# A change to a kernel

A Trainium2 kernel in raw Bass. Each change is traced through the code before it is run; then its result is given, and at the end why.

## The inputs

From the reference program:

~~~python
kernel_name = 'mk_gnn_preln_d1_gnn_r8_7d2c9c'
~~~

The reference program's inputs, by name, type and shape:

~~~text
x: float32 [6250, 128]
src: int32 [100000]
dst: int32 [100000]
edge_type_8: int32 [100000]
node_type_8: int32 [6250]
L0_gnn_Wk: float32 [2, 8, 128, 128]
L0_gnn_Wq: float32 [2, 8, 128, 128]
L0_gnn_Wv: float32 [2, 8, 128, 128]
L0_gnn_Wa: float32 [2, 8, 128, 128]
L0_gnn_pri: float32 [2, 8, 8]
L0_gnn_Watt: float32 [2, 8, 8, 16, 16]
L0_gnn_Wmsg: float32 [2, 8, 8, 16, 16]
L0_gnn_skip: float32 [2, 8]
L0_gnn_ln_g: float32 [2, 128]
L0_gnn_ln_b: float32 [2, 128]
L0_gnn_Wff: float32 [128, 128]
L0_gnn_bff: float32 [128]
~~~

## The kernel

This version passes the check below. Parts that the changes do not touch are left out, as marked.

~~~python
import concourse.bass as bass
from concourse import mybir
from contextlib import ExitStack
F32 = mybir.dt.float32
BF16 = mybir.dt.bfloat16
I32 = mybir.dt.int32
ALU = mybir.AluOpType
ACT = mybir.ActivationFunctionType
AX = mybir.AxisListType
P = 128
N = 6250
E = 100000
D = 128
H = 8
HS = D // H
TN = 8
R = 8
L = 2
# ... lines 19 to 22 left out
G = 14
GH = G * H
B = 56
# ... lines 26 to 32 left out
BIG = 1e30
# ... lines 34 to 44 left out
def constants(nc, sb, sem, weights):
# ... lines 46 to 54 left out
    c["row"] = sb("row_iota", [P, P])
    c["before"] = sb("before", [P, P])
    c["ones"] = sb("ones", [P, P])
    c["tile_mask"] = sb("tile_mask", [GH, G])
    c["head_of_row"] = sb("head_of_row", [GH, H])
    c["head_of_feature"] = sb("head_of_feature", [H, D])
# ... lines 61 to 63 left out
    with nc.sbuf_tensor("iota_i", [P, P], I32) as iota_i, nc.Block() as block:
        @block.gpsimd
        def _(pool):
            g = nc.gpsimd
            g.memset(c["ones"][:, :], 1.0).then_inc(made, 1)
# ... lines 69 to 71 left out
            one = c["ones"]
            g.affine_select(out=c["ident"][:, :], in_=one[:, :], compare_op=ALU.is_equal, fill=0.0, base=0,
# ... lines 74 to 76 left out
            g.affine_select(out=c["head_of_feature"][:, :], in_=one[0:H, :], compare_op=ALU.is_ge, fill=0.0,
                            base=0, pattern=[[1, D]], channel_multiplier=-HS).then_inc(made, 1)
            g.affine_select(out=c["tile_mask"][:, :], in_=one[0:GH, 0:G], compare_op=ALU.is_ge, fill=0.0,
                            base=0, pattern=[[-H, G]], channel_multiplier=1).then_inc(made, 1)
# ... lines 81 to 83 left out
            g.affine_select(out=c["tile_mask"][:, :], in_=c["tile_mask"][:, :], compare_op=ALU.is_ge,
                            fill=0.0, base=H - 1, pattern=[[H, G]], channel_multiplier=-1).then_inc(made, 1)
        @block.vector
        def _(dve):
            dve.wait_ge(made, 9)
            nc.vector.tensor_copy(c["number"][:, :], c["number_i"][:, :]).then_inc(copied, 1)
            nc.vector.tensor_copy(c["row"][:, :], iota_i[:, :]).then_inc(copied, 1)
            nc.vector.tensor_copy(c["type_iota"][:, :], iota_i[:, 0:TN]).then_inc(copied, 1)
            nc.vector.tensor_reduce(c["head_of_row"][:, :],
                                    c["ident"][0:GH, 0:GH].rearrange("p (g h) -> p h g", h=H),
# ... lines 94 to 101 left out
def edge_lists(nc, c, sem, x, ntype, dst, src, etype, edge_dst, edge_key, unsorted, tab, scratch, weights):
# ... lines 103 to 106 left out
    with ExitStack() as st:
        sb = lambda n, sh, d=F32: st.enter_context(nc.sbuf_tensor(n, sh, d))
        pb = lambda n, sh: st.enter_context(nc.psum_tensor(n, sh, F32))
# ... lines 110 to 115 left out
        ends_, size, tiles_, upto, shift_ = (sb(f"l_{n}", [P, TN]) for n in ("ends", "size", "tiles", "upto", "shift"))
# ... lines 117 to 126 left out
        with nc.Block() as block:
            @block.sync
            def _(sp):
# ... lines 130 to 146 left out
                sp.dma_start(scratch["q"][0:NP, :].rearrange("(p t) d -> p t d", t=NT), blank_q[:, :, :].to_broadcast([P, NT, D])).then_inc(s["stored"], 16)
                sp.wait_ge(s["stored"], 64)
            @block.vector
            def _(dve):
# ... lines 151 to 156 left out
                def per_kind(a):
                    return a[:, :].rearrange("p (k o) -> p k o", o=1).to_broadcast([P, TN, NT])
# ... lines 159 to 169 left out
                then(v.tensor_copy(tab["row_b"][:, :], c["row"][:, :]))
# ... lines 171 to 177 left out
                then(v.tensor_tensor(one_of[:, :, :], kind_of[:, :].rearrange("p (o t) -> p o t", o=1).to_broadcast([P, TN, NT]),
                                     per_kind(c["type_iota"]), ALU.is_equal))
# ... lines 180 to 190 left out
                then(v.tensor_tensor_scan(upto[:, :], tiles_[:, :], tiles_[:, :], 0.0, ALU.add, ALU.max))
                then(v.tensor_tensor(shift_[:, :], upto[:, :], tiles_[:, :], ALU.subtract))
# ... lines 193 to 199 left out
                then(v.tensor_scalar(astray[:, :], kind_of[:, :], float(TN), AWAY, ALU.is_equal, ALU.mult))
# ... lines 201 to 206 left out
                then(v.tensor_tensor(tab["at_place"][:, :, :], tab["row_b"][:, :].rearrange("p (o e) -> p o e", o=1).to_broadcast([P, NT, P]),
                                     place_lo[:, :].rearrange("p (t o) -> p t o", o=1).to_broadcast([P, NT, P]), ALU.is_equal))
                then(v.tensor_tensor(tab["in_tile"][:, :, :], tab["row_b"][:, 0:TT].rearrange("p (o e) -> p o e", o=1).to_broadcast([P, NT, TT]),
                                     place_hi[:, :].rearrange("p (t o) -> p t o", o=1).to_broadcast([P, NT, TT]), ALU.is_equal))
                then(v.tensor_scalar(hi_of[:, :], c["row"][:, 0:NT], float(NOWHERE), None, ALU.subtract))
                then(v.tensor_scalar(lo_of[:, :], hi_of[:, :], 0.0, c["number"][:, 0:1], ALU.mult, ALU.add))
                for n, a in enumerate((hi_of, lo_of)):
                    then(v.tensor_tensor(numbers[:, :, n, :], tab["in_tile"][:, :, :],
                                         a[:, :].rearrange("p (t o) -> p t o", o=1).to_broadcast([P, NT, TT]), ALU.mult))
# ... lines 216 to 219 left out
                then(v.tensor_copy(tile_n[:, :], c["row"][:, 0:TT]))
                then(v.tensor_tensor(reached[:, :, :], tile_n[:, :].rearrange("p (t o) -> p t o", o=1).to_broadcast([P, TT, TN]),
                                     upto[:, :].rearrange("p (o k) -> p o k", o=1).to_broadcast([P, TT, TN]), ALU.is_ge))
# ... lines 223 to 225 left out
                then(v.tensor_tensor(tab["type"][:, :, :], kind[:, :].rearrange("p (t o) -> p t o", o=1).to_broadcast([P, TT, TN]),
                                     c["type_iota"][:, :].rearrange("p (o k) -> p o k", o=1).to_broadcast([P, TT, TN]), ALU.is_equal))
# ... lines 228 to 234 left out
            def _(pe):
# ... lines 236 to 241 left out
                t.matmul(ps_all[:, 0:TN * NT], c["ones"][:, :], kinds, start=True, stop=True).then_inc(s["pe"], 1)
# ... lines 243 to 251 left out
            def _(act):
                act.wait_ge(s["filled"], 7 + 2 * L)
                with nc.allow_non_contiguous_dma(reason="small weights, once"):
                    for l in range(L):
                        for i, name in enumerate(("Watt", "Wmsg")):
                            for hd in range(H):
# ... lines 258 to 260 left out
                        for hd in range(H):
                            nc.scalar.dma_start(c["pri"][l][hd * HS:(hd + 1) * HS, :],
                                                weights["pri"][l, hd:hd + 1, :].to_broadcast([HS, R])).then_inc(c["relations_in"], 16)
                        nc.scalar.dma_start(c["skip"][l][:, :], weights["skip"][l:l + 1, :].to_broadcast([P, TN])).then_inc(c["relations_in"], 16)
# ... lines 265 to 270 left out
def edge_sort(nc, c, sem, edge_dst, edge_key, unsorted, slots):
    s = Signals(sem, "sort")
    C1, C2 = 10, 6
    with ExitStack() as st:
        sb = lambda n, sh, d=F32: st.enter_context(nc.sbuf_tensor(f"s_{n}", sh, d))
        dst, key = sb("dst", [P, T], I32), sb("key", [P, T], I32)
        dstf, number = sb("dstf", [P, T]), sb("number", [P, T])
        after, diag, same = sb("after", [P, P]), sb("diag", [P, P]), sb("same", [P, P])
        zero, count, run = sb("zero", [P, NT]), sb("count", [P, NT]), sb("run", [P, NT])
        col, rank, total, held, place = (sb(n, [P, 1]) for n in ("col", "rank", "total", "held", "place"))
# ... lines 281 to 289 left out
        with nc.Block() as block:
# ... lines 291 to 303 left out
            def _(dve):
                v = nc.vector
                def chain(at):
# ... lines 307 to 313 left out
                with where_unsorted(dve):
                    then = chain(0)
                    then(v.memset(zero[:, :], 0.0))
                    then(v.tensor_tensor(after[:, :], c["ones"][:, :], c["before"][:, :], ALU.subtract))
# ... lines 318 to 320 left out
                    with dve.Fori(0, T) as t:
                        dve.wait_ge(s["go"], t * 3 + 1)
                        then = chain(t * C1 + 4)
# ... lines 324 to 327 left out
                        then(v.tensor_scalar(same[:, :], ps[:, :], col[:, 0:1], None, ALU.is_equal))
                        then(v.reduce_sum(total[:, :], same[:, :], axis=AX.X))
                        then(v.tensor_tensor(same[:, :], same[:, :], after[:, :], ALU.mult))
                        then(v.reduce_sum(rank[:, :], same[:, :], axis=AX.X))
# ... lines 332 to 334 left out
                        then(v.tensor_tensor(total[:, :], total[:, :], held[:, :], ALU.add), wait=False)
                    then = chain(4 + T * C1)
# ... lines 337 to 341 left out
                    with dve.Fori(0, T) as t:
                        dve.wait_ge(s["go"], (t + T) * 3 + 2)
                        then = chain(t * C2 + (4 + T * C1 + 3))
# ... lines 345 to 353 left out
            def _(pe):
                with where_unsorted(pe):
                    with pe.Fori(0, T) as t:
                        pe.wait_ge(s["dv"], t * C1 + 7)
                        nc.tensor.matmul(ps[:, :], c["ones"][:, :], diag[:, :], start=True, stop=True).then_inc(s["pe"], 1)
                    pe.wait_ge(s["dv"], 4 + T * C1 + 1)
                    nc.tensor.matmul(ps1[:, :], c["before"][:, :], run[:, NT - 1:NT], start=True, stop=True).then_inc(s["pe"], 1)
            @block.gpsimd
            def _(pool):
# ... lines 363 to 366 left out
                with where_unsorted(pool):
                    pool.wait_ge(s["slots"], 16)
                    ready()
                    with pool.Fori(0, T) as t:
# ... lines 371 to 375 left out
                        g.indirect_dma_start(out=slots[:, :], out_offset=at(idx), in_=total[:, :], in_offset=None).then_inc(s["put"], 16)
# ... lines 377 to 394 left out
def edge_tables(nc, c, sem, x, edge_dst, edge_key, tab, scratch):
    s = Signals(sem, "tables")
    with ExitStack() as st:
        sb = lambda n, sh, d=F32: st.enter_context(nc.sbuf_tensor(n, sh, d))
# ... lines 399 to 413 left out
        has, pre, tot, run, num, cf = (sb(f"e_{n}", [P, NT]) for n in ("has", "pre", "tot", "run", "num", "cf"))
# ... lines 415 to 427 left out
        with nc.Block() as block:
            @block.sync
            def _(sp):
# ... lines 431 to 439 left out
                sp.dma_start(scratch["new"].rearrange("(p w) -> p w", w=K7), new_f[:, :]).then_inc(s["stored"], 16)
# ... lines 441 to 447 left out
                for to, of in ((tab["new"], scratch["new"]), (tab["pass"], scratch["pas"])):
                    sp.dma_start(to[:, :], of.rearrange("(p w) -> p w", p=1).to_broadcast([H, T])).then_inc(s["rows_in"], 16)
                rank_d = scratch["rank16"][0:EP].rearrange("(b g o e) -> g o b e", g=G, e=P, o=1)
                for g in range(G):
                    sp.dma_start(tab["ranks"][g * H:(g + 1) * H, :, :], rank_d[g].to_broadcast([H, B, P])).then_inc(s["lrb_in"], 16)
# ... lines 453 to 460 left out
            def _(dve):
# ... lines 462 to 483 left out
                then(v.tensor_tensor(r3, c3, c3[:, :, 0:1].to_broadcast([Q, K7, P]), ALU.subtract))
                then(v.tensor_scalar(new_f[:, :], s3[:, :, 0], -BIG, None, ALU.mult))
                v.tensor_copy(rank_b[:, :], rank[:, :]).then_inc(s["rank16"], 1)
                did(v.scalar_tensor_tensor(out=pas_f[:, :], in0=r3[:, :, P - 1], scalar=-BIG, in1=new_f[:, :],
                                           op0=ALU.mult, op1=ALU.add))
                did(v.tensor_scalar(trash[:, :], c["row"][:, 0:TT], float(P), float(NP), ALU.mult, ALU.add))
                then(v.tensor_copy(row_of[:, :, :], c["row"][:, :].rearrange("p (r o) -> p r o", o=1).to_broadcast([P, P, G])))
# ... lines 491 to 496 left out
                def hots(b, u, i):
                    if i is not None:
                        dve.wait_ge(s["counted"], b - HOTS + 1)
                    v.tensor_tensor(hot_lo[u][:, :, :], row_of[:, :, :],
                                    lo_t[:, bass.ds(b * G, G)].rearrange("p (o g) -> p o g", o=1).to_broadcast([P, P, G]),
                                    ALU.is_equal).then_inc(s["hot"], 1)
                    v.tensor_tensor(hot_hi[u][:, :, :], row_of[:, 0:NT, :],
                                    hi_t[:, bass.ds(b * G, G)].rearrange("p (o g) -> p o g", o=1).to_broadcast([P, NT, G]),
                                    ALU.is_equal).then_inc(s["hot"], 1)
# ... lines 506 to 511 left out
                then(v.tensor_scalar(has[:, :], ps_h[:, :], 1.0, None, ALU.min))
# ... lines 513 to 523 left out
                then(v.tensor_tensor(pre[:, :], pre[:, :], has[:, :], ALU.mult))
# ... lines 525 to 530 left out
                for k, a in enumerate((slot_hi, slot_lo)):
                    v.tensor_tensor(slots[:, :, k, :], tab["in_tile"][:, :, :],
                                    a[:, :].rearrange("p (t o) -> p t o", o=1).to_broadcast([P, NT, TT]), ALU.mult).then_inc(s["slots"], 1)
# ... lines 534 to 543 left out
            def _(act):
                act.wait_ge(s["pe"], 3)
                nc.scalar.activation(tiles_of(lo_t[:, :]), ps_t[1][:, 0:K7, 0:Q], ACT.Copy).then_inc(s["lows"], 1)
                act.wait_ge(s["rank_ps"], 1)
                nc.scalar.activation(tiles_of(tab["rank"][:, :]), ps_t[1][:, 0:K7, 0:Q], ACT.Copy).then_inc(s["rank_t"], 1)
            @block.tensor
            def _(pe):
# ... lines 551 to 564 left out
                def count(b, u):
                    pe.wait_ge(s["hot"], b * 2 + 2)
# ... lines 567 to 574 left out
                t.matmul(ps_s[:, 64:64 + NT], c["before"][:, :], has[:, :], start=True, stop=True)
                t.matmul(ps_s[:, 128:128 + NT], c["ones"][:, :], has[:, :], start=True, stop=True).then_inc(s["pe"], 1)
# ... lines 577 to 596 left out
def node_stage(nc, c, s, own, spent, l, tab, scratch, acc, weights, out):
    first, last = l == 0, l == L
# ... lines 599 to 603 left out
    def count(signals, at, times):
        turns = len(signals)
        before = l if signals is not ag_in else l - 1
        return 16 * (before * len(range(at % turns, TT, turns)) + times)
    with ExitStack() as st:
        sb = lambda n, sh, d=F32: st.enter_context(nc.sbuf_tensor(f"n{l}_{n}", sh, d))
        pb = lambda n, sh: st.enter_context(nc.psum_tensor(f"n{l}_{n}", sh, F32))
# ... lines 611 to 616 left out
        if first:
            off = sb("off", [P, TT])
        xr = tab["x"] if first else sb("xr", [P, TT, D]) if last else None
        if not first:
# ... lines 621 to 646 left out
        with nc.Block(no_gpsimd_drain=True) as block:
            @block.sync
            def _(sp):
# ... lines 650 to 652 left out
                if not first:
# ... lines 654 to 658 left out
                if last:
                    load(gain_in[:, :], weights["ln_g"][l - 2:l - 1, :].to_broadcast([P, D]), s["w_small"])
                    load(shift_in[:, :], weights["ln_b"][l - 2:l - 1, :].to_broadcast([P, D]), s["w_small"])
                    load(bff[:, :], weights["bff"].rearrange("(o d) -> o d", o=1).to_broadcast([P, D]), s["w_small"])
# ... lines 663 to 665 left out
            def _(dve):
                v = nc.vector
                regs = [[dve.alloc_register(f"dve_kind{l}_{u}{k}") for k in range(4)] for u in range(3)]
                if not first:
# ... lines 670 to 674 left out
                    v.tensor_tensor(by_type[:, :, :], tab["type"][:, :, :],
                                    gates[:, :].rearrange("p (o t) -> p o t", o=1).to_broadcast([P, TT, TN]), ALU.mult).then_inc(s["by_type"], 1)
# ... lines 677 to 681 left out
                if not last:
                    dve.wait_ge(c["relations_in"], 16 * 3 * (H + 1) * L)
                    v.tensor_scalar(pri[:, :], pri[:, :], float(HS) ** -0.5, None, ALU.mult).then_inc(s["pri"], 1)
                    dve.wait_ge(s["pri"], 1)
                    v.tensor_tensor(bd[0][:, :, :], bd[0][:, :, :],
                                    pri[:, :].rearrange("p (r o) -> p r o", o=1).to_broadcast([P, R, 2 * HS]),
# ... lines 688 to 693 left out
                def weights_of(i):
                    k = kind(i, first)
# ... lines 696 to 722 left out
                def statistics(i):
                    u = i % 2
                    if not first:
# ... lines 726 to 728 left out
                    v.bn_stats(stats[u][:, :], xr[:, i, 0:D] if first else h[:, i, :]).then_inc(s["stats"], 1)
# ... lines 730 to 736 left out
                def inverses(k):
# ... lines 738 to 740 left out
                    if first:
# ... lines 742 to 748 left out
                def flags(k):
                    part = slice(k * B // 4, (k + 1) * B // 4)
                    of, ranks = tab["seam"][:, part, :], tab["ranks"][:, part, :]
# ... lines 752 to 754 left out
                    v.tensor_scalar(of[:, :, 1:P], of[:, :, 1:P], -BIG, None, ALU.mult).then_inc(s["flag_ends"], 1)
# ... lines 756 to 774 left out
                def step(i):
                    if last and real(i):
                        result(i)
                    if real(i + 10) and not first:
# ... lines 779 to 783 left out
                    if real(i + 8) and not first:
# ... lines 785 to 790 left out
                    if first and i in FLAG_STEPS:
                        flags(FLAG_STEPS.index(i))
                    if real(i + 8) and not first:
# ... lines 794 to 796 left out
                    if real(i + 3) and not first:
# ... lines 798 to 806 left out
            def _(act):
                a = nc.scalar
                if not first:
                    for k in range(1, GROUPS, 2):
                        n = min(ABOUT, NT - k * ABOUT)
                        act.wait_ge(s["sums_t"], k + 1)
                        a.activation(agg[:, k * ABOUT:k * ABOUT + n, :].rearrange("p g d -> p (g d)"), wide[:, k % 4, 0:n * D], ACT.Copy).then_inc(s["agg_a"], 1)
                    a.activation(gates[:, :], skip[:, :], ACT.Sigmoid).then_inc(s["gates"], 1)
                def sums_turned(i):
# ... lines 816 to 818 left out
                    a.activation(ag_t[i % 2][:, :], ps_ag[:, 0:P], ACT.Copy).then_inc(s["ag_t"], 1)
# ... lines 820 to 828 left out
                def normed(i):
                    act.wait_ge(s["off"], i // 4 + 1)
                    a.activation(h[:, i, :], xr[:, i, 0:D], ACT.Relu, bias=off[:, i:i + 1], scale=rstd[:, i:i + 1]).then_inc(s["norm"], 1)
                def rows_turned(i):
# ... lines 833 to 835 left out
                    if first:
                        ins = a.activation(ht[i % 2][:, :], ps_turn[:, 0:P], ACT.Copy)
                    else:
                        ins = a.activation(ht[i % 2][:, :], ps_turn[:, 0:P], ACT.Identity, bias=shift[:, 0:1], scale=gain[:, 0:1])
                    ins.then_inc(s["ht"], 1)
                def rows_out(i, q):
# ... lines 842 to 845 left out
                    a.activation(kv[i % KV][:, :, :, q * 32:(q + 1) * 32].rearrange("p r a f -> p a r f"),
                                 wide[:, q, :].rearrange("p (a r f) -> p a r f", a=2, r=R), ACT.Copy).then_inc(s["kv_a"], 1)
                def projected(i):
# ... lines 849 to 851 left out
                    a.activation(kv_t[i % 2][:, :, :], pairs(ps_out), ACT.Copy).then_inc(s["kv_t"], 1)
                def queries_out(i):
# ... lines 854 to 856 left out
                    a.activation(q_sb[i % NQ][:, :], ps_out[:, 2 * P:3 * P], ACT.Copy).then_inc(s["q_sb"], 1)
                def step(i):
# ... lines 859 to 868 left out
                    if real(i + 3) and first:
                        normed(i + 3)
                    if real(i + 9) and not first:
                        silu(i + 9)
                    if real(i + 10) and not first:
# ... lines 874 to 876 left out
            def _(pe):
                t = nc.tensor
                if not first:
# ... lines 880 to 912 left out
                def relate(i):
                    pe.wait_ge(s["kv_t"], i + 1)
                    if i == 0:
                        pe.wait_ge(s["built"], 1)
                        if not first:
# ... lines 918 to 933 left out
                def step(i):
# ... lines 935 to 938 left out
                    if real(i + 9) and not first:
# ... lines 940 to 942 left out
                    if real(i + 10) and not first:
# ... lines 944 to 948 left out
            def _(pool):
                g = nc.gpsimd
                at = lambda ap, i: bass.IndirectOffsetOnAxis(ap=ap[:, i:i + 1], axis=0)
                def gather(i):
                    if i == 0:
                        pool.wait_ge(s["agg_out"], 16 * GROUPS)
                    if i >= AG:
                        pool.wait_ge(s["ag_ps"], i - AG + 1)
                    g.indirect_dma_start(out=ag[i % AG][:, :], out_offset=None, in_=scratch["agg"][:, :], in_offset=at(tab["sum_row"], i)).then_inc(ag_in[i % AG], 16)
                def put_q(i):
                    pool.wait_ge(s["q_sb"], i + 1)
                    g.indirect_dma_start(out=scratch["q"][:, :], out_offset=at(tab["slot"], i), in_=q_sb[i % NQ][:, :], in_offset=None).then_inc(q_put[i % NQ], 16)
                def put_kv(i):
                    pool.wait_ge(s["kv_a"], 2 * i + 2)
                    pool.wait_ge(s["kv_v"], 2 * i + 2)
                    g.indirect_dma_start(out=scratch["kv"].rearrange("(n r) d -> n (r d)", r=R), out_offset=at(tab["id"], i),
                                         in_=kv[i % KV][:, :, :, :].rearrange("p r a d -> p (r a d)"), in_offset=None,
                                         bounds_check=N - 1, oob_is_err=False).then_inc(kv_put[i % KV], 16)
                def put_out(i):
                    pool.wait_ge(s["y"], i + 1)
                    g.indirect_dma_start(out=out[:, :], out_offset=at(tab["id"], i), in_=y[i % NQ][:, :], in_offset=None,
                                         bounds_check=N - 1, oob_is_err=False).then_inc(q_put[i % NQ], 16)
                if not first:
                    for i in range(AG - 1):
                        gather(i)
                def step(i):
                    if real(i + 9 + AG) and not first:
                        gather(i + 9 + AG)
                    if real(i):
                        if last:
                            put_out(i)
                        else:
                            put_kv(i)
                    if real(i + 1) and not last:
                        put_q(i + 1)
                over(step)
                for u in range(NQ):
                    pool.wait_ge(q_put[u], count(q_put, u, len(range(u, TT, NQ))))
                if not last:
                    for u in range(KV):
                        pool.wait_ge(kv_put[u], count(kv_put, u, len(range(u, TT, KV))))
FOUR = 4
BANKS = 3
EDGE_TILES = -(-E // P)
SIZES = (G,) * (B - 1) + (EDGE_TILES - (B - 1) * G,)
BATCHES = len(SIZES)
FIRST = tuple(sum(SIZES[:b]) for b in range(BATCHES + 1))
FOURS = tuple(tuple(range(g, min(g + FOUR, n)) for g in range(0, n, FOUR)) for n in SIZES)
GROUP = tuple(sum(len(fours) for fours in FOURS[:b]) for b in range(BATCHES + 1))
UNTIL = tuple(FIRST[b] + four[-1] + 1 for b in range(BATCHES) for four in FOURS[b])
def edge_stage(nc, c, s, rows_in, spent, l, tab, scratch, acc, weights):
    q_in = [s[f"q_in{u}"] for u in range(2)]
    ranks_in = [s[f"ranks_in{u}"] for u in range(2)]
    EARLY = 8
    with ExitStack() as st:
        sb = lambda n, sh, d=F32: st.enter_context(nc.sbuf_tensor(f"g{l}_{n}", sh, d))
        pb = lambda n, sh: st.enter_context(nc.psum_tensor(f"g{l}_{n}", sh, F32))
        rows = [sb(f"rows{j}", [P, G, 2 * D]) for j in range(U)]
        qw = [sb(f"qw{u}", [P, G, D]) for u in range(2)]
        rank_row = sb("rank_row", [P, G * P], BF16)
        hot_t = [sb(f"hot_t{u}", [P, G, P]) for u in range(2)]
        hot = [sb(f"hot{u}", [P, G, P]) for u in range(2)]
        score = sb("score", [P, G, H])
        top, shifted, exp_t, total, alpha = (sb(n, [GH, P]) for n in ("top", "shifted", "exp_t", "total", "alpha"))
        ends = sb("ends", [GH, 4, G])
        tops, sums_of = sb("tops", [H, T + 1]), sb("sums_of", [H, T + 1])
# ... lines 1015 to 1021 stand in the diff
        ps_q = [pb(f"ps_q{u}", [P, FOUR, D]) for u in range(BANKS)]
        ps_sum = [pb(f"ps_sum{u}", [P, FOUR, P]) for u in range(BANKS)]
        ps_a, ps_b = pb("ps_a", [P, 512]), pb("ps_b", [P, 512])
# ... lines 1025 to 1031 stand in the diff
                body(b)
        def in_flight(b):
            return tuple(b - n if 0 <= b - n < BATCHES else None for n in range(3))
        def loaded(b, late):
            return 16 * sum(max(n - EARLY, 0) if late else min(n, EARLY) for n in SIZES[b % U:b + 1:U])
        def windows(engine, regs, b, g):
            if g == 0:
                at, n = FIRST[b] // G * NB, SIZES[b]
                engine.reg_load(regs[0:n], tab["w0"][0:1, at:at + n])
            return engine.snap(regs[g], min_val=0, max_val=N)
        with nc.Block(no_gpsimd_drain=True) as block:
            @block.sync
            def _(sp):
                spent.clear(sp)
                regs = [sp.alloc_register(f"sp_window{l}_{k}") for k in range(G)]
                def ranks(b):
                    of = scratch["rank16"][FIRST[b] * P:FIRST[b + 1] * P].rearrange("(o w) -> o w", o=1)
                    sp.dma_start(rank_row[:, 0:SIZES[b] * P], of.to_broadcast([P, SIZES[b] * P])).then_inc(ranks_in[b % 2], 16)
                def batch(b):
                    if b >= 2:
                        sp.wait_ge(s["spread"], GROUP[b - 1])
                    for g in range(SIZES[b]):
                        w = windows(sp, regs, b, g)
                        sp.dma_start(qw[b % 2][:, g, :], scratch["q"][bass.ds(w, P), :]).then_inc(q_in[b % 2], 16)
                    if b + 1 < BATCHES:
                        sp.wait_ge(s["hot_t"], b + 1)
                        ranks(b + 1)
                ranks(0)
                load_linears(sp, c, weights, l + 1)
                over(batch, 0)
                sp.wait_ge(c["w_in"], 16 * (3 + 4 * min(l + 1, L - 1) + (l + 1) // L))
            @block.gpsimd
            def _(pool):
                g_ = nc.gpsimd
                def batch(b):
                    for g in range(SIZES[b]):
                        if g % FOUR == 0 and b >= U:
                            pool.wait_ge(s["sums"], GROUP[b - U] + g // FOUR + 1)
                        at = FIRST[b] + g
                        g_.indirect_dma_start(out=rows[b % U][:, g, :], out_offset=None, in_=scratch["kv"][:, :],
                                              in_offset=bass.IndirectOffsetOnAxis(ap=tab["key"][:, at:at + 1], axis=0)).then_inc(rows_in[2 * (b % U) + (g >= EARLY)], 16)
                over(batch, 0)
            @block.vector
            def _(dve):
                v = nc.vector
                def one_hot(b):
                    n = SIZES[b]
                    dve.wait_ge(ranks_in[b % 2], 16 * (b // 2 + 1))
                    if b >= 2:
                        dve.wait_ge(s["spread"], GROUP[b - 1])
                    v.tensor_tensor(hot_t[b % 2][:, 0:n, :].rearrange("p g e -> p (g e)"), rank_row[:, 0:n * P], number_ps.to_broadcast([P, n * P]),
                                    ALU.is_equal).then_inc(s["hot_t"], 1)
                def one_hot_by_edge(b):
                    at, n = FIRST[b], SIZES[b]
# ... lines 1086 to 1092 stand in the diff
                        dve.wait_ge(rows_in[2 * (b % U)], loaded(b, False))
                    if k * FOUR == EARLY:
                        dve.wait_ge(rows_in[2 * (b % U) + 1], loaded(b, True))
                    half = rows[b % U][:, four[0]:four[-1] + 1, 0:D]
                    dve.wait_ge(s["spread"], GROUP[b] + k + 1)
                    v.tensor_tensor(half, half, ps_q[(GROUP[b] + k) % BANKS][:, 0:len(four), :], ALU.mult).then_inc(s["prod"], 1)
                def scores(b):
                    n = SIZES[b]
                    dve.wait_ge(s["prod"], GROUP[b + 1])
                    v.reduce_sum(score[:, 0:n, :], rows[b % U][:, 0:n, 0:D].rearrange("p g (h d) -> p g h d", h=H),
                                 axis=AX.X).then_inc(s["score"], 1)
                def of_tiles(a, rows_):
                    return c["tile_mask"][0:rows_, :].rearrange("p (o g) -> p o g", o=1).to_broadcast([rows_, 2, G]), \
                        a[0:rows_, 0:P:P - 1].rearrange("p (a o) -> p a o", o=1).to_broadcast([rows_, 2, G])
# ... lines 1107 to 1116 stand in the diff
                    v.tensor_tensor(ends[0:m, 0:2, :], mask, two, ALU.mult).then_inc(s["ends"], 1)
# ... lines 1118 to 1126 stand in the diff
                    v.reciprocal(inverse[0:m, :], total[0:m, :]).then_inc(s["chain"], 1)
                    dve.wait_ge(s["chain"], b * CHAIN + 5)
                    v.tensor_tensor(alpha[0:m, :], exp_t[0:m, :], inverse[0:m, :], ALU.mult).then_inc(s["alpha"], 1)
                def joined_tops(b):
                    at, n = FIRST[b], SIZES[b]
                    dve.wait_ge(s["ends_ps"], b + 1)
                    v.tensor_tensor_scan(tops[:, at + 1:at + 1 + n], tab["pass"][:, at:at + n], last_top[:, 0:n],
                                         tops[:, at:at + 1], ALU.add, ALU.max).then_inc(s["chain"], 1)
                    dve.wait_ge(s["chain"], b * CHAIN + 6)
                    v.tensor_tensor(before[:, 0:n], tops[:, at:at + n], tab["new"][:, at:at + n], ALU.add).then_inc(s["chain"], 1)
                    dve.wait_ge(s["chain"], b * CHAIN + 7)
                    v.tensor_tensor(joint[:, 0:n], before[:, 0:n], first_top[:, 0:n], ALU.max).then_inc(s["chain"], 1)
                    dve.wait_ge(s["chain"], b * CHAIN + 8)
                    v.tensor_tensor(below[:, 1, 0:n], first_top[:, 0:n], joint[:, 0:n], ALU.subtract).then_inc(s["below"], 1)
                    v.tensor_tensor(below[:, 0, 0:n], before[:, 0:n], joint[:, 0:n], ALU.subtract).then_inc(s["below"], 1)
                def joined_sums(b):
                    at, n = FIRST[b], SIZES[b]
                    dve.wait_ge(s["grown"], b + 1)
                    v.scalar_tensor_tensor(out=coeff[:, 0:n], in0=tab["pass"][:, at:at + n], scalar=0.0, in1=grown[:, 0, 0:n], op0=ALU.is_equal, op1=ALU.mult).then_inc(s["chain"], 1)
                    v.scalar_tensor_tensor(out=add[:, 0:n], in0=tab["pass"][:, at:at + n], scalar=0.0, in1=grown[:, 1, 0:n], op0=ALU.is_lt, op1=ALU.max).then_inc(s["chain"], 1)
                    v.tensor_tensor(part[:, 1, 0:n], grown[:, 1, 0:n], first_sum[:, 0:n], ALU.mult).then_inc(s["chain"], 1)
                    dve.wait_ge(s["chain"], b * CHAIN + 10)
                    v.tensor_tensor(add[:, 0:n], add[:, 0:n], last_sum[:, 0:n], ALU.mult).then_inc(s["chain"], 1)
                    dve.wait_ge(s["chain"], b * CHAIN + 12)
                    v.tensor_tensor_scan(sums_of[:, at + 1:at + 1 + n], coeff[:, 0:n], add[:, 0:n], sums_of[:, at:at + 1],
                                         ALU.mult, ALU.add).then_inc(s["chain"], 1)
                    dve.wait_ge(s["chain"], b * CHAIN + 13)
                    v.tensor_tensor(part[:, 0, 0:n], grown[:, 0, 0:n], sums_of[:, at:at + n], ALU.mult).then_inc(s["chain"], 1)
                    dve.wait_ge(s["chain"], b * CHAIN + 14)
                    v.tensor_tensor(whole[:, 0:n], part[:, 0, 0:n], part[:, 1, 0:n], ALU.add).then_inc(s["chain"], 1)
                    dve.wait_ge(s["chain"], b * CHAIN + 15)
                    v.reciprocal(whole[:, 0:n], whole[:, 0:n]).then_inc(s["chain"], 1)
                    dve.wait_ge(s["chain"], b * CHAIN + 16)
                    v.tensor_tensor(share[:, :, 0:n], part[:, :, 0:n], whole[:, 0:n].rearrange("p (o g) -> p o g", o=1).to_broadcast([H, 2, n]),
                                    ALU.mult).then_inc(s["share"], 1)
                def gains(b, k):
                    four, q = FOURS[b][k], GROUP[b] + k
                    dve.wait_ge(s["scale_sb"], b + 1)
                    dve.wait_ge(s["sums"], q + 1)
                    if q >= BANKS:
                        dve.wait_ge(s["joined"], UNTIL[q - BANKS])
                    v.tensor_tensor(gained[q % BANKS][:, 0:len(four)], ps_sum[q % BANKS][:, 0:len(four), 0], scale[b % 2][:, 1, four[0]:four[-1] + 1],
                                    ALU.mult).then_inc(s["gained"], 1)
                def messages(b):
                    n = SIZES[b]
                    dve.wait_ge(s["alpha_ps"], b + 1)
                    half = rows[b % U][:, 0:n, D:2 * D].rearrange("p g (h d) -> p g h d", h=H)
                    v.tensor_tensor(half, half, alpha_ps[:, 0:n * H].rearrange("p (g h o) -> p g h o", h=H, o=1).to_broadcast([P, n, H, HS]),
                                    ALU.mult).then_inc(s["message"], 1)
                def step(b):
                    new, mid, old = in_flight(b)
                    has = lambda batch, k: batch is not None and k < len(FOURS[batch])
                    if has(new, 0):
                        products(new, 0)
# ... lines 1181 to 1215 stand in the diff
            def _(act):
                a = nc.scalar
                regs = [act.alloc_register(f"act_window{l}_{k}") for k in range(G)]
                def means(b, k):
                    q = GROUP[b] + k
                    for n, g in enumerate(FOURS[b][k]):
                        w, tile = windows(act, regs, b, g), FIRST[b] + g
# ... lines 1223 to 1229 stand in the diff
                        if tile > 0:
                            act.wait_ge(s["joined"], tile)
# ... lines 1232 to 1243 stand in the diff
                    if mid is not None:
                        act.wait_ge(s["shifted"], mid + 1)
                        a.activation(exp_t[0:SIZES[mid] * H, :], shifted[0:SIZES[mid] * H, :], ACT.Exp).then_inc(s["exp_t"], 1)
                    if has(old, 0):
                        means(old, 0)
                    if has(old, 1):
                        means(old, 1)
                    if mid is not None:
                        act.wait_ge(s["below"], 2 * mid + 2)
                        a.activation(grown[:, :, 0:SIZES[mid]], below[:, :, 0:SIZES[mid]], ACT.Exp).then_inc(s["grown"], 1)
                    if has(old, 2):
                        means(old, 2)
                    if mid is not None:
                        act.wait_ge(s["scale_ps"], mid + 1)
                        a.activation(scale[mid % 2][:, :, 0:SIZES[mid]], scale_ps[:, 0:2 * SIZES[mid]].rearrange("p (a g) -> p a g", a=2), ACT.Copy).then_inc(s["scale_sb"], 1)
                    if has(old, 3):
                        means(old, 3)
                    if new is not None:
                        flags(new)
                over(step, 2)
                act.wait_ge(s["joined"], EDGE_TILES)
            @block.tensor
            def _(pe):
                t = nc.tensor
                def sums(b, k):
                    q = GROUP[b] + k
                    if k == 0:
                        pe.wait_ge(s["message"], b + 1)
                        pe.wait_ge(s["hot"], b + 1)
                    if q >= BANKS:
                        pe.wait_ge(s["joined"], UNTIL[q - BANKS])
                    for n, g in enumerate(FOURS[b][k]):
                        ins = t.matmul(ps_sum[q % BANKS][:, n, :], rows[b % U][:, g, D:2 * D], hot[b % 2][:, g, :], start=True, stop=True)
                    ins.then_inc(s["sums"], 1)
                def spread(b, k):
                    q = GROUP[b] + k
                    if k == 0:
                        pe.wait_ge(q_in[b % 2], 16 * sum(SIZES[b % 2:b + 1:2]))
                        pe.wait_ge(s["hot_t"], b + 1)
                    if q >= BANKS:
                        pe.wait_ge(s["prod"], q - BANKS + 1)
                    for n, g in enumerate(FOURS[b][k]):
                        ins = t.matmul(ps_q[q % BANKS][:, n, :], hot_t[b % 2][:, g, :], qw[b % 2][:, g, :], start=True, stop=True)
                    ins.then_inc(s["spread"], 1)
                def step(b):
                    new, mid, old = in_flight(b)
                    has = lambda batch, k: batch is not None and k < len(FOURS[batch])
                    if has(new, 0):
                        spread(new, 0)
                    if mid is not None:
                        m = SIZES[mid] * H
                        pe.wait_ge(s["score"], mid + 1)
                        t.transpose(score_t[0:m, :], score[:, 0:SIZES[mid], :].rearrange("p g h -> p (g h)"), c["ident"][:, :]).then_inc(s["score_t"], 1)
                    if has(new, 1):
                        spread(new, 1)
                    if has(old, 0):
                        sums(old, 0)
                    if has(new, 2):
                        spread(new, 2)
                    if has(old, 1):
                        sums(old, 1)
                    if mid is not None:
                        pe.wait_ge(s["ends"], 2 * mid + 2)
                        pe.wait_ge(s["alpha"], mid + 1)
                        t.matmul(ends_ps, c["head_of_row"][0:m, :], ends[0:m, :, :].rearrange("p a g -> p (a g)"), start=True, stop=True).then_inc(s["ends_ps"], 1)
                        t.transpose(alpha_ps[:, 0:m], alpha[0:m, :], c["ident"][0:m, 0:m]).then_inc(s["alpha_ps"], 1)
                    if has(new, 3):
                        spread(new, 3)
                    if has(old, 2):
                        sums(old, 2)
                    if has(old, 3):
                        sums(old, 3)
                    if mid is not None:
                        pe.wait_ge(s["share"], mid + 1)
                        t.matmul(scale_ps[:, 0:2 * SIZES[mid]], c["head_of_feature"][:, :], share[:, :, 0:SIZES[mid]], start=True, stop=True).then_inc(s["scale_ps"], 1)
                over(step, 2)
CHAIN = 16
def gnn(nc: bass.Bass, x, src, dst, edge_type_8, node_type_8, Wk, Wq, Wv, Wa, pri, Watt, Wmsg, skip, ln_g, ln_b,
# ... lines 1322 to 1326 left out
    scratch = dict(w0=dram("window_starts", [B * NB], I32), agg=dram("node_agg", [NP, D]), rank16=dram("edge_rank16", [EP + G * P], BF16), new=dram("tile_new", [T], BF16),
                   pas=dram("tile_pass", [T], BF16), rows=dram("node_rows", [TT * P, D]),
                   q=dram("node_q", [NP + TT * P, D]), kv=dram("node_kv", [N * R, 2 * D]))
    with ExitStack() as st:
        sb = lambda n, s, d=F32: st.enter_context(nc.sbuf_tensor(n, s, d))
        sem = lambda n: st.enter_context(nc.semaphore(n))
        c = constants(nc, sb, sem, weights)
        tab = dict(key=sb("edge_key_sb", [P, T + U * G], I32), tile_type=sb("tile_type", [1, TT], I32),
                   seam=sb("seam_flags", [GH, B, P + 1], BF16),
                   w0=sb("window_starts_sb", [1, B * NB], I32), new=sb("tile_new_sb", [H, T], BF16),
                   id=sb("node_id", [P, TT], I32), slot=sb("node_slot", [P, TT], I32), sum_row=sb("node_sum_row", [P, TT], I32), type=sb("node_type", [P, TT, TN], BF16))
        tab["pass"] = sb("tile_pass_sb", [H, T], BF16)
# ... lines 1339 to 1343 left out
        tab["ranks"] = early.enter_context(nc.sbuf_tensor("tile_ranks", [GH, B, P], BF16))
# ... lines 1345 to 1379 left out
~~~

## The check

Each version is built for the chip and then run in the instruction-level simulator with its race detector on. The run must end, and the outputs must be finite and agree with the reference within bounds. A version can fail by a data race, a semaphore race, a deadlock, NaN or inf, wrong values, a read of memory that it has not written, or a refusal by the build. The simulator fills memory that was never written with NaN and refuses most reads of bytes that still belong to an earlier tile.

## Change 1, to the kernel above

~~~diff
--- before.py
+++ after.py
@@ -1015,7 +1015,6 @@
         before, joint, coeff, add = (sb(n, [H, G]) for n in ("before", "joint", "coeff", "add"))
         below, grown, part, share = (sb(n, [H, 2, G]) for n in ("below", "grown", "part", "share"))
         whole = sb("whole", [H, G])
-        seam = sb("seam", [GH, P + 1], BF16)
         same = sb("same", [GH, P + 1], BF16)
         scale = [sb(f"scale{u}", [P, 2, G]) for u in range(2)]
         gained = [sb(f"gained{u}", [P, FOUR]) for u in range(BANKS)]
@@ -1025,7 +1024,7 @@
         score_t, ends_ps = ps_a[0:GH, 0:P], ps_a[0:H, P:P + 4 * G]
         fwd, upto, number_ps = ps_a[0:GH, 2 * P:3 * P], ps_a[0:GH, 3 * P:4 * P], ps_a[:, 2 * P - 1:2 * P]
         inverse = fwd
-        alpha_ps, scale_ps = ps_b[:, 0:GH], ps_b[:, P:P + 2 * G]
+        alpha_ps, scale_ps, row_ps = ps_b[:, 0:GH], ps_b[:, P:P + 2 * G], ps_b[:, 2 * P:3 * P]
         first_top, last_top, first_sum, last_sum = (ends_ps[:, n * G:(n + 1) * G] for n in range(4))
         def over(body, more):
             for b in range(BATCHES + more):
@@ -1086,7 +1085,7 @@
                     if b >= 2:
                         dve.wait_ge(s["sums"], GROUP[b - 1])
                     v.tensor_tensor(hot[b % 2][:, 0:n, :], tab["rank"][:, at:at + n].rearrange("p (g o) -> p g o", o=1).to_broadcast([P, n, P]),
-                                    c["row"][:, :].rearrange("p (o r) -> p o r", o=1).to_broadcast([P, n, P]), ALU.is_equal).then_inc(s["hot"], 1)
+                                    row_ps.rearrange("p (o r) -> p o r", o=1).to_broadcast([P, n, P]), ALU.is_equal).then_inc(s["hot"], 1)
                 def products(b, k):
                     four = FOURS[b][k]
                     if k == 0:
@@ -1107,10 +1106,9 @@
                 def own_maxima(b):
                     m = SIZES[b] * H
                     dve.wait_ge(s["score_t"], b + 1)
-                    dve.wait_ge(s["flags"], 2 * b + 2)
-                    v.tensor_tensor_scan(fwd[0:m, :], seam[0:m, 0:P], score_t[0:m, :], -BIG, ALU.add, ALU.max).then_inc(s["chain"], 1)
+                    v.tensor_tensor_scan(fwd[0:m, :], tab["seam"][0:m, b, 0:P], score_t[0:m, :], -BIG, ALU.add, ALU.max).then_inc(s["chain"], 1)
                     dve.wait_ge(s["chain"], b * CHAIN + 1)
-                    v.tensor_tensor_scan(top[0:m, ::-1], seam[0:m, 1:P + 1][:, ::-1], fwd[0:m, ::-1], -BIG, ALU.add, ALU.max).then_inc(s["chain"], 1)
+                    v.tensor_tensor_scan(top[0:m, ::-1], tab["seam"][0:m, b, 1:P + 1][:, ::-1], fwd[0:m, ::-1], -BIG, ALU.add, ALU.max).then_inc(s["chain"], 1)
                     dve.wait_ge(s["chain"], b * CHAIN + 2)
                     v.tensor_tensor(shifted[0:m, :], score_t[0:m, :], top[0:m, :], ALU.subtract).then_inc(s["shifted"], 1)
                     mask, two = of_tiles(top, m)
@@ -1118,9 +1116,10 @@
                 def own_shares(b):
                     m = SIZES[b] * H
                     dve.wait_ge(s["exp_t"], b + 1)
+                    dve.wait_ge(s["flags"], b + 1)
                     v.tensor_tensor_scan(upto[0:m, :], same[0:m, 0:P], exp_t[0:m, :], 0.0, ALU.mult, ALU.add).then_inc(s["chain"], 1)
                     dve.wait_ge(s["chain"], b * CHAIN + 3)
-                    v.tensor_tensor_scan(total[0:m, ::-1], seam[0:m, 1:P + 1][:, ::-1], upto[0:m, ::-1], -BIG, ALU.add, ALU.max).then_inc(s["chain"], 1)
+                    v.tensor_tensor_scan(total[0:m, ::-1], tab["seam"][0:m, b, 1:P + 1][:, ::-1], upto[0:m, ::-1], -BIG, ALU.add, ALU.max).then_inc(s["chain"], 1)
                     dve.wait_ge(s["chain"], b * CHAIN + 4)
                     mask, two = of_tiles(total, m)
                     v.tensor_tensor(ends[0:m, 2:4, :], mask, two, ALU.mult).then_inc(s["ends"], 1)
@@ -1181,35 +1180,37 @@
                     if mid is not None:
                         one_hot_by_edge(mid)
                         own_maxima(mid)
-                    if has(old, 0):
-                        gains(old, 0)
                     if has(new, 1):
                         products(new, 1)
                     if b + 1 < BATCHES:
                         one_hot(b + 1)
+                    if has(old, 0):
+                        gains(old, 0)
                     if mid is not None:
                         own_shares(mid)
+                    if mid is not None:
+                        joined_tops(mid)
+                        messages(mid)
                     if has(old, 1):
                         gains(old, 1)
                     if mid is not None:
-                        joined_tops(mid)
-                        messages(mid)
                         joined_sums(mid)
                     if has(new, 2):
                         products(new, 2)
                     if has(new, 3):
                         products(new, 3)
+                    if new is not None:
+                        scores(new)
                     if has(old, 2):
                         gains(old, 2)
-                    if new is not None:
-                        scores(new)
                     if has(old, 3):
                         gains(old, 3)
                 v.memset(acc[:, :], 0.0).then_inc(s["zeroed"], 1)
                 v.memset(tops[:, 0:1], -BIG).then_inc(s["zeroed"], 1)
                 v.memset(sums_of[:, 0:1], 0.0).then_inc(s["zeroed"], 1)
                 v.tensor_copy(number_ps, c["number"][:, :]).then_inc(s["zeroed"], 1)
-                dve.wait_ge(s["zeroed"], 4)
+                v.tensor_copy(row_ps, c["row"][:, :]).then_inc(s["zeroed"], 1)
+                dve.wait_ge(s["zeroed"], 5)
                 one_hot(0)
                 over(step, 2)
             @block.scalar
@@ -1223,7 +1224,7 @@
                         if n == 0:
                             act.wait_ge(s["gained"], q + 1)
                         if tile == 0:
-                            act.wait_ge(s["zeroed"], 4)
+                            act.wait_ge(s["zeroed"], 5)
                         else:
                             act.wait_ge(s["copied"], tile)
                         a.activation(acc[:, bass.ds(w + 1, P - 1)], ps_sum[q % BANKS][:, n, 1:P], ACT.Copy).then_inc(s["copied"], 1)
@@ -1232,12 +1233,10 @@
                         at = acc[:, bass.ds(w, 1)]
                         a.activation(at, at, ACT.Identity, scale=scale[b % 2][:, 0, g:g + 1], bias=gained[q % BANKS][:, n:n + 1]).then_inc(s["joined"], 1)
                 def flags(b):
-                    m, first = SIZES[b] * H, FIRST[b] % G * H
+                    m = SIZES[b] * H
                     if b >= 1:
                         act.wait_ge(s["alpha"], b)
-                    of_batch = tab["seam"][first:first + m, FIRST[b] // G, :]
-                    a.activation(seam[0:m, :], of_batch, ACT.Copy).then_inc(s["flags"], 1)
-                    a.activation(same[0:m, :], of_batch, ACT.Relu, bias=c["ones"][first:first + m, 0:1]).then_inc(s["flags"], 1)
+                    a.activation(same[0:m, :], tab["seam"][0:m, b, :], ACT.Relu, bias=c["ones"][0:m, 0:1]).then_inc(s["flags"], 1)
                 def step(b):
                     new, mid, old = in_flight(b)
                     has = lambda batch, k: batch is not None and k < len(FOURS[batch])
~~~

### Trace

1. The hunks, in order.
   - SBUF tile `seam` [GH, P+1] is removed.
   - `row_ps` is added: columns 256:384 of `ps_b`.
   - `one_hot_by_edge` reads `row_ps` instead of `c["row"]`.
   - `own_maxima` reads `tab["seam"][0:m, b, ...]` and loses its `flags` wait.
   - `own_shares` gains the wait `flags >= b + 1` and reads `tab["seam"]`.
   - The DVE step is reordered: `gains(old,0)` moves after `one_hot(b+1)`, `joined_tops`/`messages` move before `gains(old,1)`, and `scores(new)` moves before `gains(old,2)`.
   - A fifth `zeroed` increment is added, and both waits become 5.
   - ACT `flags` keeps only the `same` activation.

2. Sizes. EDGE_TILES = ceil(100000/128) = 782, and 55*14 = 770, so SIZES is 14 fifty-five times and then 12. BATCHES = 56. Each batch has groups of four tiles: 4 groups for n=14 and 3 for n=12. GROUP[b] = 4b up to b=55, and GROUP[56] = 223.

3. Is the seam index the same data? The old code took `first = FIRST[b] % G * H`. FIRST[b] = 14b, so first = 0 and FIRST[b] // G = b. The new slice `tab["seam"][0:m, b, :]` names the same rows. With b=55, m = 96 and index 55 is within B=56. Both tiles are BF16, so the values are identical. `tab["seam"]` was already read in this stage by ACT. It is produced in the first node stage, whose writer lines are partly left out.

4. Do the `flags` counts match? There is now one increment per batch, and `own_shares(b)` waits for b+1. ACT `flags(b)` is issued at step b and `own_shares(b)` at step b+1. For b=0 the wait is 1; for b=55 it is 56. Overwriting `same` for batch b waits on `alpha >= b`, which follows the `own_shares(b-1)` scan that reads it. `own_maxima` no longer reads anything that `flags` writes. This closes.

5. Is `row_ps` legal and written in time? It is F32 [P,128]. `ps_b` holds 512 fp32 values, exactly one 2 KiB bank. `alpha_ps` takes 0:112, `scale_ps` 128:156 and `row_ps` 256:384, so bytes are disjoint. DVE writes it with `v.tensor_copy(row_ps, c["row"][:, :])`, and DVE waits for `zeroed` 5 before `over`. The reader has one PSUM input beside an SBUF one. Later start=True matmuls clear bits, not data, as the Trainium skill's PSUM page states. The values survive, but all three regions share one bank.

6. Can the new order deadlock? Take step b with new, mid and old all present.
   - `products(new,1)` needs `spread(new,1)`, which PE issues before `sums(old,0)`, so delaying `gains(old,0)` does not block it.
   - `joined_tops(mid)` needs `ends_ps`, after `sums(old,1)`. That one waits for `joined` of the group three back, (old-1, 2), already served by the previous step's gains and means.
   - `joined_sums(mid)` needs `grown`. ACT issues it after `means(old,1)`, which needs `gains(old,1)`, placed before it on DVE.
   - `scores(new)` needs only DVE's own `prod`, and `spread(new,3)` precedes `sums(old,2)` on PE.
   
   `scores(new)` overwrites `score` after `own_maxima` has waited for `score_t`. No cycle appears. The CHAIN numbering keeps its issue order.

7. Who else touches the `ps_b` bank? PE writes `alpha_ps` and `scale_ps`, DVE reads `alpha_ps` in `messages`, and ACT reads `scale_ps` in `a.activation(scale[mid % 2]..., scale_ps..., ACT.Copy)`. The Trainium skill's PSUM page states that two engines on one bank and quadrant at once raise a collision, ACT read against DVE read included, even at disjoint columns. Every new `row_ps` read therefore needs an order against both.

8. Is `one_hot_by_edge(mid+1)` after the PE write of `scale_ps(mid)`? On PE the `scale_ps` matmul ends step b, followed by `spread(new,0)` of step b+1. DVE runs `products(new,0)` before `one_hot_by_edge`, waiting on that spread. Matmuls complete in program order, so the write is finished while a new batch exists. The next PE write, `alpha_ps`, waits for `alpha(mid+1)`, after the DVE read. At steps up to 55 the PE side closes.

9. Step 56 has new = None, mid = 55, old = 54. DVE issues no products first. `one_hot_by_edge(55)` waits `sums >= GROUP[54]` = 216, the end of `sums(53,3)`. In PE step 55, `sums(53,3)` comes just before the matmul into `scale_ps` for batch 54, whose `share` wait is already met by DVE's `joined_sums(54)`. The preceding `gains(53,3)` waits for sums 216, `scale_sb` 54 and `joined` UNTIL[212]; none covers `scale_ps(54)`. That PE write and the DVE read of `row_ps` are unordered in one bank.

10. Is the ACT copy of `scale_ps(mid)` ordered with the next `one_hot_by_edge`? A middle trip, step 10 to step 11:
   - ACT waits `scale_ps >= 10` (mid = 9), reads `ps_b`, then increments `scale_sb` to 10.
   - DVE, after `joined_sums(9)`, runs `products(10,2)` and `(10,3)`, `scores(10)`, and `gains(8,2)` and `(8,3)`. The gains need `scale_sb >= 9` and, for q = 35, `joined` UNTIL[32], the group (8,0). ACT finishes that group before the copy.
   - At step 11, `products(11,0)` waits on a spread, which says nothing about ACT's copy.
   - `one_hot_by_edge(10)` waits for `sums >= GROUP[9]` = 36, again nothing about ACT's copy.
   - The first wait for `scale_sb >= 10` is in `gains(9,0)`, after the read.
   
   The ACT read and the `row_ps` read are therefore unordered. The DVE read spans 14*128 elements per partition, so the window is long.

11. Were the older accesses covered? `messages(10)` comes after `gains(9,0)`, hence after `scale_sb >= 10`. PE's `alpha_ps(10)` waits on `alpha`, issued in `own_shares(10)`, also after `gains(9,0)`. Both remain ordered after the reorder. `number_ps` in `ps_a` is read by `one_hot(b+1)` between the `score_t` wait and `alpha`, so PE is kept out. The gap concerns only the new `row_ps` read, which sits earlier in the step than any `scale_sb` wait.

12. Weighing. Seam indexing, counts, scan data and deadlock close. The remaining fault is the shared `ps_b` bank: ACT's `scale_ps` read against DVE's `row_ps` read from the early steps on, and PE's write of `scale_ps(54)` against the same kind of read at step 56. The bytes are disjoint, so values would stay right if banks went unchecked. The forecast is a PSUM bank conflict, with some doubt over how strictly disjoint columns or two reads are treated.

Verdict before the run: it fails with a data race (chance of passing: 35 in 100).

### Result

The version failed with a data race.

~~~text
PsumBankConflict: PSUM bank conflict (core 0): DVE READ(g0_ps_b) and the earlier Activation READ(g0_ps_b) both use PSUM bank 7, partitions 0-31, and nothing orders them: the earlier instruction is Activation instruction #413 and engine DVE is only synchronized with Activation instructions through #412.
Prior Instruction I-17552 : ACT Activation wait:S[edges_scale_ps]>=1 out=[dt.float32@g0_scale0_set:[[28, 128], [1, 28]]] in=[dt.float32@g0_ps_b_set+128:[[512, 128], [1, 28]], 0, 1, 0] func=ActivationFunctionType.Copy  update:S[edges_scale_sb]++1
Current Instruction I-13324 : DVE TensorTensor out=[dt.float32@g0_hot1_set:[[1792, 128], [1, 1792]]] in=[dt.bfloat16@edge_rank_sb_set+14:[[784, 128], [1, 14], [0, 128]], dt.float32@g0_ps_b_set+256:[[512, 128], [0, 14], [1, 128]]] op=AluOpType.is_equal  update:S[edges_hot]++1
~~~

## Trying a fix

Step 10 found this kind of pair. ACT #413 is the batch 0 copy from `ps_b+128` (`scale_ps`); DVE's read at `+256` (`row_ps`) fills `hot1`, batch 1. Waiting for `scale_sb >= b` inside `one_hot_by_edge` covers both ACT's read and the PE write behind it.

~~~diff
--- before.py
+++ after.py
@@ -1085,4 +1085,6 @@
                     if b >= 2:
                         dve.wait_ge(s["sums"], GROUP[b - 1])
+                    if b >= 1:
+                        dve.wait_ge(s["scale_sb"], b)
                     v.tensor_tensor(hot[b % 2][:, 0:n, :], tab["rank"][:, at:at + n].rearrange("p (g o) -> p g o", o=1).to_broadcast([P, n, P]),
                                     row_ps.rearrange("p (o r) -> p o r", o=1).to_broadcast([P, n, P]), ALU.is_equal).then_inc(s["hot"], 1)
~~~

`scale_sb` reaches b when ACT has copied batch b-1, itself after PE's write, so step 56 closes too. That copy needs only `joined_sums(b-1)` and `gains(b-2, 2)`, both earlier on DVE: no deadlock. The next increment needs `share(b)`, issued after this wait, so the count is safe. `alpha_ps` follows `alpha`, after the read. A second fault in the reordered step or in unprinted lines is the remaining risk. Chance of passing: 88 in 100.

The patched version passed the check.

The run confirms the order that the added wait gives; a chip was not tried. The patch cures the fault and keeps every hunk, giving up the overlap of `one_hot_by_edge(b)` with ACT's copy for batch b-1. "That copy needs only" is too narrow: PE's `scale_ps` matmul follows `spread(new, 3)` and `sums(old, 3)`, whose waits are also met. By the printed code, placing `one_hot_by_edge(mid)` between `gains(old, 0)` and `own_shares(mid)` would serve too, since `gains(old, 0)` waits for the same count of `scale_sb`; that was not run.

## Why change 1 failed

The Trainium skill's PSUM page gives the rule: two engines on one bank and quadrant need an order, reads against reads included. The passing kernel read `c["row"]` from SBUF here, and its `messages` read of the bank came after `gains(old, 0)`. A chip could be harmed too, whenever the two reads overlap in time: the page measured such reads, disjoint columns included, as raising the collision error, mostly with wrong data.

The trace in hindsight. The forecast before the run was right. Step 10 alone found the reported kind of pair; step 9 found a different one. Step 10 argued from batches 9 and 10; the run stopped at an earlier pair of the same kind.

The result settles step 12's doubt about two reads at disjoint columns. Step 9's second fault, PE's `scale_ps` write for batch 54 against `one_hot_by_edge(55)`, was not run to a report. The patched version lacks it, since `scale_sb >= 55` implies that this write is complete. Step 3 rested partly on left-out lines for the writer of `tab["seam"]`.

To carry over. When a constant operand moves from SBUF into spare columns of a shared PSUM bank, check each new access against every other engine's access to that bank in the same quadrants, reads included, and find the wait that puts one of the two after the other, on whichever engine it stands.
